# A change to a kernel

A Trainium2 kernel in Tile for eight cores. Each change is traced through the code before it is run; then its result is given, and at the end why.

## The reference

~~~python
import numpy as np
import jax
import jax.numpy as jnp
def _softmax(x, axis=-1):
    return jax.nn.softmax(x, axis=axis)
def _gelu(x):
    return jax.nn.gelu(x, approximate=True)
def _silu(x):
    return jax.nn.silu(x)
def _sigmoid(x):
    return jax.nn.sigmoid(x)
def _layernorm(x, axis=-1, eps=1e-05):
    m = jnp.mean(x, axis=axis, keepdims=True)
    v = jnp.var(x, axis=axis, keepdims=True)
    return (x - m) / jnp.sqrt(v + eps)
def _scatter_add(tgt, idx, src, axis=0):
    return tgt.at[idx].add(src)
def _segment_sum(src, seg, n):
    return jax.ops.segment_sum(src, seg, n)
kernel_name = 'mk_sandwich_d1_jaxref_r8_2447eb'
def setup_float32(seed: int=0):
    np.random.seed(seed)
    _w = jnp.asarray
    def _L0_attn_setup():
        import jax, jax.numpy as jnp
        import numpy as np
        EMBED_DIM = 256
        N_HEADS = 16
        HEAD_DIM = EMBED_DIM // N_HEADS
        B, T = (2, 256)
        def rope(x, pos):
            half = HEAD_DIM // 2
            freqs = 10000.0 ** (-jnp.arange(half, dtype=jnp.float32) / half)
            theta = pos[:, None].astype(jnp.float32) * freqs[None, :]
            sin = jnp.sin(theta)[None, None, :, :]
            cos = jnp.cos(theta)[None, None, :, :]
            x1 = x[..., 0::2]
            x2 = x[..., 1::2]
            return jnp.concatenate([x1 * cos - x2 * sin, x1 * sin + x2 * cos], axis=-1)
        key = jax.random.key(0)
        k1, k2, k3, k4, k5 = jax.random.split(key, 5)
        bound_qkv = 1.0 / np.sqrt(EMBED_DIM)
        return {'x': jax.random.normal(k1, (B, T, EMBED_DIM), dtype=jnp.float32), 'w_qkv': jax.random.uniform(k2, (3 * EMBED_DIM, EMBED_DIM), minval=-bound_qkv, maxval=bound_qkv), 'b_qkv': jax.random.uniform(k3, (3 * EMBED_DIM,), minval=-bound_qkv, maxval=bound_qkv), 'w_out': jax.random.uniform(k4, (EMBED_DIM, EMBED_DIM), minval=-bound_qkv, maxval=bound_qkv), 'b_out': jax.random.uniform(k5, (EMBED_DIM,), minval=-bound_qkv, maxval=bound_qkv)}
    _L0_attn_in = _L0_attn_setup()
    def _L0_ffn_setup():
        import jax, jax.numpy as jnp
        import numpy as np
        B, S, D, H = (4, 256, 256, 1024)
        def fwht(x):
            orig_shape = x.shape
            n = orig_shape[-1]
            x = x.reshape(-1, n)
            h = 1
            while h < n:
                xb = x.reshape(-1, n // (2 * h), 2, h)
                a = xb[:, :, 0, :]
                b = xb[:, :, 1, :]
                x = jnp.stack([a + b, a - b], axis=2).reshape(-1, n)
                h *= 2
            scale = jnp.asarray(1.0 / np.sqrt(n), dtype=x.dtype)
            return (x * scale).reshape(orig_shape)
        key = jax.random.key(0)
        kx, k1, k2, k3 = jax.random.split(key, 4)
        x = jax.random.normal(kx, (B, S, D), dtype=jnp.float32)
        W1 = jax.random.normal(k1, (H, D), dtype=jnp.float32) * (1.0 / np.sqrt(D))
        W2 = jax.random.normal(k2, (D, H), dtype=jnp.float32) * (1.0 / np.sqrt(H))
        W3 = jax.random.normal(k3, (H, D), dtype=jnp.float32) * (1.0 / np.sqrt(D))
        return {'x': x, 'W1': W1, 'W2': W2, 'W3': W3}
    _L0_ffn_in = _L0_ffn_setup()
    _d = {'L0_attn_x': _L0_attn_in['x'], 'L0_attn_w_qkv': _L0_attn_in['w_qkv'], 'L0_attn_b_qkv': _L0_attn_in['b_qkv'], 'L0_attn_w_out': _L0_attn_in['w_out'], 'L0_attn_b_out': _L0_attn_in['b_out'], 'L0_ffn_W1': _L0_ffn_in['W1'], 'L0_ffn_W2': _L0_ffn_in['W2'], 'L0_ffn_W3': _L0_ffn_in['W3']}
    _x0 = _d['L0_attn_x']
    _d['L0_attn_x'] = jax.random.normal(jax.random.fold_in(jax.random.key(0), 1), (4, 512, 256), dtype=_x0.dtype)
    del _x0
    return _d
def reference_float32(L0_attn_x, L0_attn_w_qkv, L0_attn_b_qkv, L0_attn_w_out, L0_attn_b_out, L0_ffn_W1, L0_ffn_W2, L0_ffn_W3):
    def _L0_attn_ref(x, w_qkv, b_qkv, w_out, b_out):
        import jax, jax.numpy as jnp
        import numpy as np
        EMBED_DIM = 256
        N_HEADS = 16
        HEAD_DIM = EMBED_DIM // N_HEADS
        B, T = (2, 256)
        def rope(x, pos):
            half = HEAD_DIM // 2
            freqs = 10000.0 ** (-jnp.arange(half, dtype=jnp.float32) / half)
            theta = pos[:, None].astype(jnp.float32) * freqs[None, :]
            sin = jnp.sin(theta)[None, None, :, :]
            cos = jnp.cos(theta)[None, None, :, :]
            x1 = x[..., 0::2]
            x2 = x[..., 1::2]
            return jnp.concatenate([x1 * cos - x2 * sin, x1 * sin + x2 * cos], axis=-1)
        Bn, Tn, D = x.shape
        qkv = x @ w_qkv.T + b_qkv
        q, k, v = jnp.split(qkv, 3, axis=-1)
        def reshape(t):
            return t.reshape(Bn, Tn, N_HEADS, HEAD_DIM).transpose(0, 2, 1, 3)
        q, k, v = map(reshape, (q, k, v))
        pos = jnp.arange(Tn)
        q = rope(q, pos)
        k = rope(k, pos)
        scale = HEAD_DIM ** (-0.5)
        attn = jnp.einsum('bhqd,bhkd->bhqk', q, k) * scale
        causal = jnp.triu(jnp.ones((Tn, Tn), dtype=bool), k=1)
        attn = jnp.where(causal[None, None], -jnp.inf, attn)
        attn = jax.nn.softmax(attn, axis=-1)
        out = jnp.einsum('bhqk,bhkd->bhqd', attn, v)
        out = out.transpose(0, 2, 1, 3).reshape(Bn, Tn, D)
        return out @ w_out.T + b_out
    def _L0_ffn_ref(x, W1, W2, W3):
        import jax, jax.numpy as jnp
        import numpy as np
        B, S, D, H = (4, 256, 256, 1024)
        def fwht(x):
            orig_shape = x.shape
            n = orig_shape[-1]
            x = x.reshape(-1, n)
            h = 1
            while h < n:
                xb = x.reshape(-1, n // (2 * h), 2, h)
                a = xb[:, :, 0, :]
                b = xb[:, :, 1, :]
                x = jnp.stack([a + b, a - b], axis=2).reshape(-1, n)
                h *= 2
            scale = jnp.asarray(1.0 / np.sqrt(n), dtype=x.dtype)
            return (x * scale).reshape(orig_shape)
        up_gate = jnp.einsum('bsd,hd->bsh', x, W1)
        up_lin = jnp.einsum('bsd,hd->bsh', x, W3)
        hidden = jax.nn.silu(up_gate) * up_lin
        hidden = fwht(hidden)
        out = jnp.einsum('bsh,dh->bsd', hidden, W2)
        return out
    x = L0_attn_x
    x = x + _layernorm(_L0_attn_ref(_layernorm(x, axis=-1), L0_attn_w_qkv, L0_attn_b_qkv, L0_attn_w_out, L0_attn_b_out), axis=-1)
    x = x + _layernorm(_L0_ffn_ref(_layernorm(x, axis=-1), L0_ffn_W1, L0_ffn_W2, L0_ffn_W3), axis=-1)
    return x
_drawn_inputs = setup_float32
def setup_float32(seed=0):
    import zlib
    import numpy as np
    out = dict(_drawn_inputs(seed))
    spreads = {}
    factors = {}
    for name, (base, spread) in spreads.items():
        noise = np.random.default_rng([zlib.crc32(name.encode()), seed]).standard_normal(out[name].shape)
        drawn = base * np.exp(spread * noise) if base else spread * noise
        out[name] = jnp.asarray(drawn.astype(out[name].dtype))
    for name, factor in factors.items():
        out[name] = (out[name] * factor).astype(out[name].dtype)
    return out
def setup_inputs():
    return {k: jnp.asarray(v).astype(jnp.bfloat16) for k, v in setup_float32(0).items()}
def reference(**inputs):
    out = reference_float32(**{k: v.astype(jnp.float32) for k, v in inputs.items()})
    return jax.tree.map(lambda v: v.astype(jnp.bfloat16), out)
~~~

## The kernel

This version passes the check below.

~~~python
from contextlib import ExitStack
import numpy as np
import ml_dtypes
import concourse.bass as bass
import concourse.tile as tile
from concourse import mybir
from concourse.replica_groups import (
    PhysicalAddress,
    get_dma_mask_from_physical,
    logical_to_physical_core_id,
)
BF = mybir.dt.bfloat16
F32 = mybir.dt.float32
ACT = mybir.ActivationFunctionType
ALU = mybir.AluOpType
NP_BF = ml_dtypes.bfloat16
EPS = 1e-5
def input_shard_spec():
    return {
        "L0_attn_x": (("core_a", "core_b"), None, None),
        "L0_ffn_W1": (("core_a", "core_b", "hbm"), None),
        "L0_ffn_W2": (("core_a", "core_b", "hbm"), None),
        "L0_ffn_W3": (("core_a", "core_b", "hbm"), None),
    }
C_ID, C_R, C_H, C_ONE, C_I32 = 0, 128, 256, 384, 448
N_CA = 448 + 8 * 256
B_MASK, B_SEL, B_CS = 0, 128, 192
N_CB = 192 + 1024
def _had(n):
    had = np.array([[1.0]])
    while had.shape[0] < n:
        had = np.block([[had, had], [had, -had]])
    return had
def _const_a():
    a = np.zeros((128, N_CA), np.float32)
    a[:, C_ID:C_ID + 128] = np.eye(128)
    for i in range(64):
        a[2 * i + 1, C_R + 2 * i] = -1.0
        a[2 * i, C_R + 2 * i + 1] = 1.0
    a[:, C_H:C_H + 128] = _had(128) / 32.0
    a[:, C_ONE:C_ONE + 16] = 1.0
    a[:, C_ONE + 48:C_ONE + 64] = 1.0
    h8 = _had(8)
    for s in range(8):
        for o in range(8):
            a[:32, C_I32 + s * 256 + o * 32:C_I32 + s * 256 + (o + 1) * 32] = h8[o, s] * np.eye(32)
    return a.astype(NP_BF)
def _rope(pos):
    freqs = 10000.0 ** (-np.arange(8, dtype=np.float64) / 8)
    th = freqs[(np.arange(128) % 16) // 2][:, None] * pos[None, :]
    return np.cos(th), np.sin(th)
def _const_cs():
    c, s = _rope(np.arange(512.0))
    return np.concatenate([c, s], axis=1).astype(NP_BF)
def _const_b():
    out = np.zeros((2, 128, N_CB), np.float32)
    for p in range(2):
        c, s_ = _rope(2.0 * np.arange(256) + p)
        odd = (np.arange(128) // 16) % 2
        for T in range(2):
            for v in range(2):
                for s, tab in enumerate((c, s_)):
                    o = B_CS + T * 512 + v * 256 + s * 128
                    out[p, :, o:o + 128] = tab[:, T * 128:(T + 1) * 128] * (odd == v)[:, None]
        m = np.arange(128)[:, None] <= 2 * np.arange(64)[None, :] + p
        out[p, :, B_MASK:B_MASK + 64] = m
        out[p, :, B_MASK + 64:B_MASK + 128] = m
        for i in range(64):
            out[p, 2 * i + p, B_SEL + i] = 1.0
    return out.astype(NP_BF)
def _const_m():
    out = np.zeros((2, 128, 1040), np.float32)
    for p in range(2):
        out[p, :, 1024:] = np.arange(128)[:, None] // 32 == (np.arange(16)[None, :] % 8) // 2
        for T in range(2):
            out[p, :, T * 512:(T + 1) * 512] = np.where(np.arange(512)[None, :] <= 256 * T + 2 * np.arange(128)[:, None] + p, 0.0, -1e30)
    return out
def kernel(tc, ins, outs):
    nc = tc.nc
    x, wqkv, bqkv = ins["L0_attn_x"], ins["L0_attn_w_qkv"], ins["L0_attn_b_qkv"]
    wout, bout = ins["L0_attn_w_out"], ins["L0_attn_b_out"]
    w1, w2, w3 = ins["L0_ffn_W1"], ins["L0_ffn_W2"], ins["L0_ffn_W3"]
    out = outs[0]
    ca_d = nc.inline_tensor(_const_a(), name="const_a")
    cs_d = nc.inline_tensor(_const_cs(), name="const_cs")
    cb_d = nc.inline_tensor(_const_b(), name="const_b")
    cm_d = nc.inline_tensor(_const_m(), name="const_m")
    GROUPS = [list(range(8))]
    E = mybir.EngineType
    ALL = {E.PE, E.Activation, E.DVE, E.Pool, E.SP}
    with ExitStack() as st:
        sb = st.enter_context(tc.sbuf_pool(name="sb", bufs=1))
        wk = st.enter_context(tc.sbuf_pool(name="wk", bufs=2))
        ps = st.enter_context(tc.psum_pool(name="ps", bufs=1))
        manual = ExitStack()
        manual.enter_context(tc.manual_schedule(engines=ALL))
        def psS(dt=F32, shape=(128, 2, 512)):
            return ps.tile(list(shape), dt, name="psS", tag="S", bufs=2)
        def psB(dt=F32, shape=(128, 512)):
            return ps.tile(list(shape), dt, name="psB", tag="B", bufs=4)
        xk = sb.tile([128, 4, 256], BF, name="xk")
        xs = x[0, :, :].rearrange("(t p) d -> p t d", p=128)
        ca = sb.tile([128, C_I32], BF, name="ca")
        ca8 = sb.tile([32, 2048], BF, name="ca8")
        cb = sb.tile([128, N_CB], BF, name="cb")
        cs = sb.tile([128, 2, 512], BF, name="cs")
        brow = sb.tile([128, 512], BF, name="brow")
        bqk = sb.tile([128, 512], BF, name="bqk")
        bcol = sb.tile([128, 2], BF, name="bcol")
        w13 = sb.tile([128, 2, 256], BF, name="w13")
        w2c = sb.tile([32, 1024], BF, name="w2c")
        wo = sb.tile([128, 2, 256], BF, name="wo")
        borow = sb.tile([1, 256], BF, name="borow")
        xr = sb.tile([128, 2, 256], BF, name="xr")
        csv = cs_d[:, :].rearrange("p (s t) -> p s t", s=2)
        wqv = wqkv[:, :].rearrange("(two g f) d -> f g two d", f=128, g=2)
        wq = sb.tile([128, 2, 2, 256], BF, name="wq")
        wv = sb.tile([128, 2, 256], BF, name="wv")
        nc.gpsimd.memset(brow[:], 0.0)
        nc.gpsimd.memset(bqk[:], 0.0)
        nc.sync.dma_start(out=xk[:, 0:2, :], in_=xs[:, 0:2, :])
        nc.scalar.dma_start(out=ca[:, 0:256], in_=ca_d[:, 0:256])
        nc.scalar.dma_start(out=wq[:, 0, :, :], in_=wqv[:, 0, 0:2, :])
        nc.scalar.dma_start(out=wq[:, 1, :, :], in_=wqv[:, 1, 0:2, :])
        nc.scalar.preload_act_table_set("natural_log_exp_and_others")
        pid = nc.sync.partition_id()
        par = pid % 2
        cbp = cb_d[bass.ds(par, 1), :, :].rearrange("o p c -> (o p) c")
        nc.sync.dma_start(out=cb[:, 0:B_CS + 512], in_=cbp[:, 0:B_CS + 512])
        nc.sync.dma_start(out=brow[0:1, :], in_=bqkv[0:512].rearrange("(o f) -> o f", o=1))
        nc.sync.dma_start(out=cs[:, :, 0:256], in_=csv[:, :, 0:256])
        nc.sync.dma_start(out=xk[:, 2:4, :], in_=xs[:, 2:4, :])
        nc.sync.dma_start(out=w13[:, 0, :], in_=w1[:, :])
        nc.sync.dma_start(out=w13[:, 1, :], in_=w3[:, :])
        nc.sync.dma_start(out=w2c[:], in_=w2[:, :])
        nc.sync.dma_start(out=ca8[:], in_=ca_d[0:32, C_I32:])
        nc.sync.dma_start(out=wv[:], in_=wqkv[512:768, :].rearrange("(r f) d -> f r d", f=128))
        nc.sync.dma_start(out=ca[:, 256:C_I32], in_=ca_d[:, 256:C_I32])
        nc.sync.dma_start(out=cs[:, :, 256:512], in_=csv[:, :, 256:512])
        nc.sync.dma_start(out=cb[:, B_CS + 512:], in_=cbp[:, B_CS + 512:])
        nc.sync.dma_start(out=wo[:], in_=wout[:, :].rearrange("(r f) d -> f r d", f=128))
        nc.sync.dma_start(out=borow[:], in_=bout[:].rearrange("(o f) -> o f", o=1))
        cm = sb.tile([128, 1040], F32, name="cm")
        with nc.allow_non_contiguous_dma(reason="small bias columns"):
            nc.sync.dma_start(out=bcol[:], in_=bqkv[512:768].rearrange("(r f) -> f r", f=128))
        nc.sync.dma_start(
            out=xr[:],
            in_=x[0, :, :].rearrange("(T q two) d -> q T two d", T=2, q=128, two=2)[:, :, bass.ds(par, 1), :].rearrange("q T o d -> q T (o d)"),
        )
        nc.sync.dma_start(out=cm[:], in_=cm_d[bass.ds(par, 1), :, :].rearrange("o p c -> (o p) c"))
        ident = ca[:, C_ID:C_ID + 128]
        warm = sb.tile([128, 512], BF, name="warm")
        nc.vector.memset(warm[:], 0.0)
        onerow = sb.tile([128, 256], BF, name="onerow")
        nc.vector.memset(onerow[:], 1.0)
        eps_t = sb.tile([128, 1], F32, name="eps_t")
        nc.vector.memset(eps_t[:], EPS)
        vp = sb.tile([128, 4, 16, 32], BF, name="vp")
        nc.gpsimd.memset(vp[:], 0.0)
        mhalf = sb.tile([128, 2], F32, name="mhalf")
        nc.gpsimd.memset(mhalf[:], -0.5)
        def warm_pe(n, p=None):
            p = psB() if p is None else p
            for _ in range(n):
                nc.tensor.matmul(p[:], warm[:, 0:128], warm[:], start=True, stop=True)
        def warm_s(n, cnt):
            for i in range(cnt):
                nc.tensor.matmul(pS[n][:, i % 2, 448:512], warm[:, 0:128], warm[:, 0:64], start=True, stop=True)
        def ln_rstd(mv, n, name):
            rs = wk.tile([128, n], F32, name="rs_" + name)
            nc.gpsimd.tensor_scalar(rs[:], mv[:, :, 1], EPS, None, ALU.add)
            nc.gpsimd.tensor_tensor(rs[:], rs[:], mhalf[:, 0:n], ALU.pow)
            return rs
        def ln_bn(src_list, name, between=lambda: None):
            n = len(src_list)
            stt = wk.tile([128, n, 6], F32, name="bst_" + name)
            mv = wk.tile([128, n, 2], F32, name="mv_" + name)
            for i, s in enumerate(src_list):
                nc.vector.bn_stats(stt[:, i, :], s)
            between()
            for i in range(n):
                nc.vector.bn_aggr(mv[:, i, :], stt[:, i, :])
            return mv
        def ln_rstd_act(mv, n, name):
            lnv = wk.tile([128, n], F32, name="lnv_" + name)
            nc.scalar.activation(lnv[:], mv[:, :, 1], ACT.Ln, bias=eps_t[:])
            rs = wk.tile([128, n], F32, name="rs_" + name)
            nc.scalar.activation(rs[:], lnv[:], ACT.Exp, scale=-0.5)
            return rs
        wT = sb.tile([128, 2, 2, 2, 256], BF, name="wT")
        def prep_wqk_mm(g):
            pw = psS(F32, (128, 2, 2, 256))
            for k in range(2):
                for w in range(2):
                    nc.tensor.matmul(pw[:, k, w, :], wq[:, g, w, k * 128:(k + 1) * 128], ca[:, C_ID:C_ID + 256], start=True, stop=True)
            return pw
        wvT = sb.tile([128, 2, 256], BF, name="wvT")
        def prep_bias():
            pr = lambda ap, o: ap.rearrange("p (f two) -> p f two", two=2)[:, :, o]
            nc.gpsimd.tensor_scalar(pr(bqk[0:1, :], 0), pr(brow[0:1, :], 1), -1.0, None, ALU.mult)
            nc.gpsimd.tensor_copy(pr(bqk[0:1, :], 1), pr(brow[0:1, :], 0))
        def brw(s, r):
            return (brow, bqk)[s][:, r * 128:(r + 1) * 128]
        xT = sb.tile([128, 2, 4, 192], BF, name="xT")
        idsel = cb[:, B_SEL:B_SEL + 64]
        def front_xh(T, mv, rs):
            xh = wk.tile([128, 2, 256], BF, name="xh", tag="xh")
            for i in range(2):
                nc.vector.tensor_scalar(xh[:, i, :], xk[:, 2 * T + i, :], mv[:, i, 0:1], rs[:, i:i + 1], ALU.subtract, ALU.mult)
            return xh
        def front_xT_mm(xh, i, p):
            for k in range(2):
                nc.tensor.matmul(p[:, k, 0:128], xh[:, i, k * 128:(k + 1) * 128], ident, start=True, stop=True)
                nc.tensor.matmul(p[:, k, 128:192], xh[:, i, k * 128:(k + 1) * 128], idsel, start=True, stop=True)
            return p
        kT = sb.tile([128, 2, 512], BF, name="kT")
        qT = sb.tile([128, 2, 2, 256], BF, name="qT")
        csO = [cb[:, B_CS + T * 512:B_CS + (T + 1) * 512].rearrange("p (v s t) -> p v s t", v=2, s=2) for T in range(2)]
        def q_mm(T, g, p):
            for s in range(2):
                nc.tensor.matmul(p[:, s, :], brw(s, g), onerow[:, 0:128], start=True, stop=False)
                for k in range(2):
                    nc.tensor.matmul(p[:, s, :], wT[:, g, k, 0, s * 128:(s + 1) * 128], xT[:, k, 2 * T:2 * T + 2, 128:192], start=False, stop=(k == 1))
            return p
        def q_rope1(T, g, p):
            tq = wk.tile([128, 2, 2, 128], BF, name="tq", tag="tq")
            nc.vector.tensor_tensor(tq[:], p[:].unsqueeze(1).to_broadcast([128, 2, 2, 128]), csO[T], ALU.mult)
            return tq
        def q_rope2(T, g, tq, eng):
            eng.tensor_tensor(qT[:, g, :, T * 128:(T + 1) * 128], tq[:, :, 0, :], tq[:, :, 1, :], ALU.add)
        def k_mm(T, g, p):
            for s in range(2):
                nc.tensor.matmul(p[:, s, :], brw(s, 2 + g), onerow[:], start=True, stop=False)
                for k in range(2):
                    nc.tensor.matmul(p[:, s, :], wT[:, g, k, 1, s * 128:(s + 1) * 128], xT[:, k, 2 * T:2 * T + 2, 0:128], start=False, stop=(k == 1))
            return p
        def k_rope1(T, g, p):
            tk = wk.tile([128, 2, 256], BF, name="tk", tag="tk")
            nc.vector.tensor_tensor(tk[:], p[:], cs[:, :, T * 256:(T + 1) * 256], ALU.mult)
            return tk
        def k_rope2(T, g, tk, eng):
            eng.tensor_tensor(kT[:, g, T * 256:(T + 1) * 256], tk[:, 0, :], tk[:, 1, :], ALU.add)
        def v_mm(T, p):
            for i in range(2):
                for k in range(2):
                    nc.tensor.matmul(p[:, i, :], xT[:, k, 2 * T + i, 0:128], wvT[:, k, :], start=(k == 0), stop=(k == 1))
            return p
        def v_copy(T, p):
            for v in range(2):
                nc.scalar.copy(
                    vp[:, 2 * T:2 * T + 2, :, :].rearrange("p t (h v) c -> p t h v c", v=2)[:, :, :, v, 16 * v:16 * v + 16],
                    p[:].rearrange("p t (h v c) -> p t h v c", v=2, c=16)[:, :, :, v, :],
                )
        mask2 = cb[:, B_MASK:B_MASK + 128]
        aT = sb.tile([128, 2, 256], BF, name="aT")
        onesv = [ca[:, C_ONE:C_ONE + 32], ca[:, C_ONE + 32:C_ONE + 64]]
        BLK = (
            ((1, 64, 64, 0), (0, 0, 128, 64)),
            ((0, 128, 128, 0), (1, 128, 128, 128), (3, 192, 64, 256), (2, 128, 128, 320)),
        )
        PVO = ((0, 1), (0, 1, 2, 3))
        def scores(T, g, v, pS, ip, base):
            for kt, q0, n, off in BLK[T]:
                for ii in range(2):
                    i = 2 * ip + ii
                    sl = slice(32 * i, 32 * i + 32)
                    nc.tensor.matmul(pS[:, ii, base + off:base + off + n], kT[sl, g, kt * 128:(kt + 1) * 128], qT[sl, g, v, q0:q0 + n], start=True, stop=True, tile_position=(32 * i, 0))
        def pv(T, g, v, po, pl, ips, pts, base, first, last, ws=(0, 1)):
            blks = {b[0]: b for b in BLK[T]}
            for kt in PVO[T]:
                _, q0, n, off = blks[kt]
                qs = slice(q0 - 128 * T, q0 - 128 * T + n)
                for w in ws:
                    for ip, p in zip(ips, pts):
                        for ii in range(2):
                            i = 2 * ip + ii
                            sl = slice(32 * i, 32 * i + 32)
                            h = g * 8 + 2 * i + v
                            f, l = first and kt == PVO[T][0], last and kt == PVO[T][-1]
                            lhs = (vp[:, kt, h, :], onesv[v])[w]
                            nc.tensor.matmul((po, pl)[w][sl, qs], lhs, p[:, ii, base + off:base + off + n], start=f, stop=l, tile_position=(0, 32 * i))
        rls = {}
        LIM = 40.0
        okt = sb.tile([128, 8, 128], BF, name="okt")
        nok = [0]
        def s_check(lnl, n, eng=nc.gpsimd):
            for op, lim in ((ALU.is_ge, -LIM), (ALU.is_le, LIM)):
                eng.tensor_scalar(okt[:, nok[0]:nok[0] + n, :], lnl[:], lim, None, op)
                nok[0] += n
        flag = sb.tile([1, 1], mybir.dt.int32, name="flag")
        okc = sb.tile([128, 1], BF, name="okc")
        pc = []
        def flag_bank():
            pc.append(psB(F32, (128, 512)))
        def s_flag1():
            for i in range(8):
                nc.tensor.matmul(pc[0][:, 0:1], okt[:, i, :], onerow[:, 0:1], start=(i == 0), stop=(i == 7))
        def warm_f(cnt):
            for i in range(cnt):
                nc.tensor.matmul(pc[0][:], warm[:, 0:128], warm[:], start=True, stop=True)
        def s_flag2():
            nc.vector.tensor_scalar(okc[:], pc[0][:, 0:1], 1024.0, None, ALU.is_equal)
        def s_flag3():
            nc.tensor.matmul(pc[0][0:1, 1:2], okc[:], onerow[:, 0:1], start=True, stop=True)
        def s_flag4():
            nc.vector.tensor_scalar(flag[:], pc[0][0:1, 1:2], 128.0, None, ALU.not_equal)
        def s_load(engines):
            return nc.values_load(flag[:], engines=engines, skip_runtime_bounds_check_because="the value only chooses a branch")
        def accs(T, w, g0, g1):
            if T == 0:
                if 0 not in acc:
                    acc[0] = psB(F32, (128, 2, 2, 128))
                return acc[0][:, "ol".index(w), g0:g1, :]
            if w not in acc:
                acc[w] = psB(F32, (128, 2, 128))
            return acc[w][:, g0:g1, :]
        def acc1(T, w, g):
            return accs(T, w, g, g + 1).rearrange("p o c -> p (o c)")
        def norm_l(T, g0, g1):
            n = g1 - g0
            lnl = wk.tile([128, n, 128], F32, name="lnl", tag="lnl")
            nc.scalar.activation(lnl[:], accs(T, "l", g0, g1), ACT.Ln)
            rl = rls[T, g0] = wk.tile([128, n, 128], F32, name="rl", tag="rl")
            nc.scalar.activation(rl[:], lnl[:], ACT.Exp, scale=-1.0)
            return lnl, n
        def norm_a(T, g0, g1):
            nc.vector.tensor_tensor(aT[:, g0:g1, T * 128:(T + 1) * 128], accs(T, "o", g0, g1), rls[T, g0][:], ALU.mult)
        STEPS = [(0, g, None, ip) for g in range(2) for ip in range(2)] + [(1, g, v, ip) for g in range(2) for v in range(2) for ip in range(2)]
        pS, pt, acc = {}, {}, {}
        def s_mm(n):
            T, g, v, ip = STEPS[n]
            pS[n] = psS()
            if T == 0:
                for v in range(2):
                    scores(0, g, v, pS[n], ip, 192 * v)
            else:
                scores(1, g, v, pS[n], ip, 0)
                warm_s(n, 2 if n > 8 else 0)
        def s_exp(n):
            T, g, v, ip = STEPS[n]
            w = 384 if T == 0 else 448
            p = pt[n] = wk.tile([128, 2, w], BF, name=f"pt{T}", tag=f"pt{T}", bufs=4 + 4 * T)
            nc.scalar.activation(p[:], pS[n][:, :, 0:w], ACT.Exp, scale=0.25)
        def s_mask(n, eng):
            T, g, v, ip = STEPS[n]
            p = pt[n]
            if T == 0:
                m = p[:].rearrange("p i (v c) -> p (i v) c", v=2)[:, :, 0:128]
                eng.tensor_tensor(m, m, mask2.unsqueeze(1).to_broadcast([128, 4, 128]), ALU.mult)
            else:
                eng.tensor_tensor(p[:, :, 256:384], p[:, :, 256:384], mask2.unsqueeze(1).to_broadcast([128, 2, 128]), ALU.mult)
        def s_pv1(n):
            T, g, v, ip = STEPS[n]
            po, pl = (acc1(T, w, g) for w in "ol")
            pv(1, g, v, po, pl, [ip], [pt[n]], 0, v == 0, v == 1)
        def s_pv2(n):
            T, g, v, ip = STEPS[n]
            po, pl = (acc1(T, w, g) for w in "ol")
            two = [pt[n - 1], pt[n]]
            if T == 0:
                for w in range(2):
                    for v in range(2):
                        pv(0, g, v, po, pl, [0, 1], two, 192 * v, v == 0, v == 1, (w,))
            else:
                pv(1, g, v, po, pl, [0, 1], two, 0, v == 0, v == 1)
        mine = sb.tile([128, 512], BF, name="mine")
        mine2 = sb.tile([128, 256], BF, name="mine2")
        every = sb.tile([128, 8, 512], BF, name="every")
        every2 = sb.tile([128, 8, 256], BF, name="every2")
        def prep_tr():
            p = psB(BF, (128, 1024))
            for k in range(2):
                for w in range(2):
                    c = k * 256 + w * 128
                    nc.tensor.transpose(p[:, c:c + 128], w13[:, w, k * 128:(k + 1) * 128], ident)
            for k in range(2):
                for r in range(2):
                    c = 512 + k * 256 + r * 128
                    nc.tensor.transpose(p[:, c:c + 128], wv[:, r, k * 128:(k + 1) * 128], ident)
            return p
        def prep_w2(pu, lo, hi):
            for s in range(lo, hi):
                nc.tensor.matmul(pu[:, 0, :], w2c[:, s * 128:(s + 1) * 128], ca8[:, s * 256:(s + 1) * 256], start=(s == 0), stop=(s == 7))
        def prep_w2b(u2, pu):
            nc.tensor.matmul(pu[:, 1, :], ca[:, C_H:C_H + 128], u2[:], start=True, stop=True)
        share = {}
        def share_start():
            share["st"] = ExitStack()
            cc = share["cc"] = share["st"].enter_context(tc.collective(replica_groups=GROUPS, shared_outs=[every[:], every2[:]], sems=2))
            share["inc"] = cc.remote_dma_broadcast_einops(every[:], mine[:], remote_sem=cc.sems[0], repeat="R p f -> S p R f")
        def share_second():
            cc = share["cc"]
            share["inc2"] = cc.remote_dma_broadcast_einops(every2[:], mine2[:], remote_sem=cc.sems[1], repeat="R p f -> S p R f")
        def share_wait():
            cc = share["cc"]
            cc.wait_inc(cc.sems[0], share["inc"], acquire=[every[:]])
        def share_wait2():
            cc = share["cc"]
            cc.wait_inc(cc.sems[1], share["inc2"], acquire=[every2[:]])
            share["st"].close()
        woT = sb.tile([128, 2, 256], BF, name="woT")
        brow2 = sb.tile([1, 256], BF, name="brow2")
        def prep_wo():
            p = psB(BF, (128, 2, 256))
            for k in range(2):
                for r in range(2):
                    nc.tensor.transpose(p[:, k, r * 128:(r + 1) * 128], wo[:, r, k * 128:(k + 1) * 128], ident)
            return p
        def prep_bo():
            pb = psB(F32, (1, 256))
            for k in range(2):
                nc.tensor.matmul(pb[:], bcol[:, k:k + 1], woT[:, k, :], start=(k == 0), stop=(k == 1))
            return pb
        x1 = sb.tile([128, 2, 256], F32, name="x1")
        fin = sb.tile([128, 2, 256], BF, name="fin")
        xmv = sb.tile([128, 2, 2], F32, name="xmv")
        vxe = sb.tile([128, 2], F32, name="vxe")
        xrc = sb.tile([128, 2, 256], F32, name="xrc")
        def res_bn():
            stt = wk.tile([128, 2, 6], F32, name="bst_x")
            for T in range(2):
                nc.vector.bn_stats(stt[:, T, :], xr[:, T, :])
            for T in range(2):
                nc.vector.bn_aggr(xmv[:, T, :], stt[:, T, :])
        def res_c():
            nc.gpsimd.tensor_scalar(vxe[:], xmv[:, :, 1], EPS, None, ALU.add)
            for T in range(2):
                nc.gpsimd.tensor_scalar(xrc[:, T, :], xr[:, T, :], xmv[:, T, 0:1], 2.0 / 256, ALU.subtract, ALU.mult)
        class Chain:
            def __init__(c, T):
                c.T = T
                c.pd = None
                c.zT = sb.tile([128, 2, 128], BF, name=f"zT{T}")
                c.hid = sb.tile([128, 8, 128], BF, name=f"hid{T}")
            def rstd(c, mv, name):
                name = f"{name}{c.T}"
                return ln_rstd_act(mv, 1, name) if name == "l41" else ln_rstd(mv, 1, name)
            def a_mm0(c):
                c.py = psB(F32, (128, 256))
                nc.tensor.matmul(c.py[:], onerow[0:1, 0:128], brow2[:], start=True, stop=False)
            def a_mm(c):
                sl = slice(c.T * 128, (c.T + 1) * 128)
                for k in range(2):
                    nc.tensor.matmul(c.py[:], aT[:, k, sl], woT[:, k, :], start=False, stop=(k == 1))
            def a_bn(c, *between):
                between = list(between) + [lambda: None] * 5
                u = c.u = wk.tile([128, 6], F32, name="u", tag="u")
                c.mv = ln_bn([c.py[:]], f"l2{c.T}", between[0])
                between[1]()
                nc.vector.tensor_scalar(u[:, 0:1], c.mv[:, 0, 1:2], EPS, None, ALU.add)
                c.rs = wk.tile([128, 1], F32, name="rs2", tag="rs2")
                nc.gpsimd.tensor_tensor(c.rs[:], u[:, 0:1], mhalf[:, 0:1], ALU.pow)
                between[2]()
                nc.vector.reciprocal(u[:, 1:2], u[:, 0:1])
                between[3]()
                nc.vector.tensor_scalar(u[:, 2:3], u[:, 1:2], c.mv[:, 0, 1:2], vxe[:, c.T:c.T + 1], ALU.mult, ALU.add)
                between[4]()
            def a_cov(c):
                scr = wk.tile([128, 256], F32, name="scr", tag="scr")
                nc.vector.scalar_tensor_tensor(scr[:], c.py[:], 1.0, xrc[:, c.T, :], ALU.mult, ALU.mult, accum_out=c.u[:, 3:4])
            def a_yc(c):
                c.yc = wk.tile([128, 256], F32, name="yc", tag="yc")
                nc.vector.tensor_scalar(c.yc[:], c.py[:], c.mv[:, 0, 0:1], None, ALU.subtract)
            def b_x(c):
                nc.vector.scalar_tensor_tensor(x1[:, c.T, :], c.yc[:], c.rs[:], xr[:, c.T, :], ALU.mult, ALU.add)
            def b_rs(c):
                u = c.u
                nc.vector.tensor_scalar(u[:, 4:5], c.rs[:], u[:, 3:4], u[:, 2:3], ALU.mult, ALU.add)
                c.rs3 = wk.tile([128, 1], F32, name="rs3", tag="rs3")
                nc.gpsimd.tensor_tensor(c.rs3[:], u[:, 4:5], mhalf[:, 0:1], ALU.pow)
            def c_z(c):
                c.z = wk.tile([128, 256], BF, name="z", tag="z")
                nc.vector.tensor_scalar(c.z[:], x1[:, c.T, :], xmv[:, c.T, 0:1], c.rs3[:], ALU.subtract, ALU.mult)
            def c_t(c):
                c.c_t1()
                c.c_t2()
            def c_t1(c):
                pz = c.pz = psB(BF, (128, 2, 128))
                for k in range(2):
                    nc.tensor.transpose(pz[:, k, :], c.z[:, k * 128:(k + 1) * 128], ident)
            def c_t2(c):
                nc.vector.tensor_copy(c.zT[:], c.pz[:])
                c.pg, c.sg = {}, {}
            def f_mm(c, jp, spare=True):
                pg = psS(F32, (128, 2, 2, 256))[:, :, :, 0:128] if spare and jp < 2 - c.T else psB(F32, (128, 2, 2, 128))
                c.pg[jp] = pg
                for w in range(2):
                    for jj in range(2):
                        for k in range(2):
                            o = k * 256 + w * 128
                            nc.tensor.matmul(pg[:, w, jj, :], every[:, 2 * jp + jj, o:o + 128], c.zT[:, k, :], start=(k == 0), stop=(k == 1))
                c.sg[jp] = wk.tile([128, 2, 128], BF, name="sg", tag="sg", bufs=4)
                nc.scalar.activation(c.sg[jp][:], pg[:, 0, :, :], ACT.Silu)
            def f_mul(c, jp):
                nc.vector.tensor_tensor(c.hid[:, 2 * jp:2 * jp + 2, :], c.pg[jp][:, 1, :, :], c.sg[jp][:], ALU.mult)
            def d_mm(c, lo=0, hi=8):
                if c.pd is None:
                    c.pd = psB(F32, (128, 256))[:] if c.T else psS(F32, (128, 4, 256))[:, 0, :]
                for j in range(lo, hi):
                    nc.tensor.matmul(c.pd, c.hid[:, j, :], every2[:, :, j * 32:(j + 1) * 32], start=(j == 0), stop=(j == 7))
            def d_bn(c):
                c.mv = ln_bn([c.pd], f"l4{c.T}")
                c.rs = c.rstd(c.mv, "l4")
                c.yc = wk.tile([128, 256], F32, name="yc", tag="yc")
                nc.vector.tensor_scalar(c.yc[:], c.pd, c.mv[:, 0, 0:1], None, ALU.subtract)
            def e(c):
                nc.vector.scalar_tensor_tensor(fin[:, c.T, :], c.yc[:], c.rs[:], x1[:, c.T, :], ALU.mult, ALU.add)
        def exact():
            att = sb.tile([128, 512], BF, name="att")
            qf = sb.tile([128, 128], BF, name="qf")
            sf = sb.tile([128, 512], F32, name="sf")
            ef = sb.tile([128, 512], F32, name="ef")
            eb = sb.tile([128, 512], BF, name="eb")
            eT = sb.tile([128, 4, 128], BF, name="eT")
            mx = sb.tile([128, 4], F32, name="mx")
            qv = qT[:].rearrange("p g v t -> p (g v) t")
            vv = vp[:].rearrange("p t h c -> p t (h c)")
            with tc.For_i(0, 32) as th:
                T, h = th // 16, th % 16
                g, v = h // 8, h % 2
                nc.vector.tensor_scalar(qf[:], qv[:, bass.ds(g * 2 + v, 1), bass.ds(T * 128, 128)].rearrange("p o t -> p (o t)"), cm[:, bass.ds(h + 1024, 1)], None, ALU.mult)
                pf = psB()
                nc.tensor.matmul(pf[:], qf[:], kT[:, bass.ds(g, 1), :].rearrange("p o t -> p (o t)"), start=True, stop=True)
                nc.vector.tensor_tensor(sf[:], pf[:], cm[:, bass.ds(T * 512, 512)], ALU.add)
                nc.vector.reduce_max(mx[:, 0:1], sf[:], axis=mybir.AxisListType.X)
                nc.vector.tensor_scalar(mx[:, 1:2], mx[:, 0:1], -0.25, None, ALU.mult)
                nc.scalar.activation(ef[:], sf[:], ACT.Exp, bias=mx[:, 1:2], scale=0.25)
                nc.vector.reduce_sum(mx[:, 2:3], ef[:], axis=mybir.AxisListType.X)
                nc.vector.reciprocal(mx[:, 3:4], mx[:, 2:3])
                nc.vector.tensor_scalar(eb[:], ef[:], mx[:, 3:4], None, ALU.mult)
                pe = psB(BF, (128, 4, 128))
                for kt in range(4):
                    nc.tensor.transpose(pe[:, kt, :], eb[:, kt * 128:(kt + 1) * 128], ident)
                nc.vector.tensor_copy(eT[:], pe[:])
                po = psB(F32, (128, 16))
                for kt in range(4):
                    nc.tensor.matmul(po[:], eT[:, kt, :], vv[:, kt, bass.ds(h * 32 + v * 16, 16)], start=(kt == 0), stop=(kt == 3))
                nc.vector.tensor_copy(att[:, bass.ds(T * 256 + h * 16, 16)], po[:])
            for T in range(2):
                pa = psB(BF, (128, 2, 128))
                for g in range(2):
                    nc.tensor.transpose(pa[:, g, :], att[:, T * 256 + g * 128:T * 256 + (g + 1) * 128], ident)
                nc.vector.tensor_copy(aT[:, :, T * 128:(T + 1) * 128], pa[:])
            for c in (c0, c1):
                c.a_mm0()
                c.a_mm()
                c.a_bn()
                c.a_cov()
                c.a_yc()
                c.b_rs()
                c.b_x()
                c.c_z()
                c.c_t()
            for jp in range(4):
                c0.f_mm(jp, False)
                c0.f_mul(jp)
        fin_all = sb.tile([128, 4, 2, 2, 256], BF, name="fin_all")
        ov = out[:, :, :].rearrange("b (T q two) d -> q b T two d", T=2, q=128, two=2)
        gather = ExitStack()
        def gather_start():
            return gather.enter_context(tc.collective(replica_groups=GROUPS, shared_outs=[fin_all[:]], sems=2))
        def send(T):
            for arm in tc.SwitchCoreId([E.Pool]):
                rank = arm.logical % 8
                node = arm.pa.node_id
                if rank:
                    dst = logical_to_physical_core_id(arm.logical - rank, node)
                    pa = PhysicalAddress.from_phys(dst, node_id=node)
                    cc.remote_dma(
                        fin_all[:, rank // 2, T, rank % 2, :],
                        fin[:, T, :],
                        remote_sem=cc.sems[T],
                        pid=pa.pnc,
                        routing_id=pa.rid,
                        dma_engine_mask=get_dma_mask_from_physical(arm.pa.phys, dst),
                    )
        def collect(T):
            for arm in tc.SwitchCoreId([E.Pool, E.SP, E.Activation] if T else [E.Pool, E.SP]):
                rank = arm.logical % 8
                node = arm.pa.node_id
                if rank == 0:
                    dst = logical_to_physical_core_id(arm.logical, node)
                    total = 0
                    for r in range(1, 8):
                        src = logical_to_physical_core_id(arm.logical + r, node)
                        total += bin(get_dma_mask_from_physical(src, dst)).count("1")
                    if T == 0:
                        cc.wait_entry_barrier(synchronizes=[fin_all[:]])
                    else:
                        nc.sync.dma_start(out=ov[:, 0, :, 0, :], in_=fin[:])
                    cc.wait_inc(cc.sems[T], total, acquire=[fin_all[:, :, T, :, :]])
                    nc.sync.dma_start(out=ov[:, 1:4, T, :, :].rearrange("q b p d -> q b (p d)"), in_=fin_all[:, 1:4, T, :, :].rearrange("q b p d -> q b (p d)"))
                    eng = nc.scalar if T else nc.sync
                    eng.dma_start(out=ov[:, 0, T, 1, :], in_=fin_all[:, 0, T, 1, :])
        V = nc.vector
        G = nc.gpsimd
        warm_pe(6)
        mv0 = ln_bn([xk[:, 0, :], xk[:, 1, :]], "l10")
        rs0 = ln_rstd_act(mv0, 2, "l10")
        pw0 = prep_wqk_mm(0)
        nc.scalar.copy(wT[:, 0, 0, :, :], pw0[:, 0, :, :])
        nc.scalar.copy(wT[:, 0, 1, :, :], pw0[:, 1, :, :])
        prep_bias()
        xh0 = front_xh(0, mv0, rs0)
        px0 = front_xT_mm(xh0, 0, psB(F32, (128, 2, 192)))
        px1 = front_xT_mm(xh0, 1, psB(F32, (128, 2, 192)))
        V.tensor_copy(xT[:, :, 0, :], px0[:])
        nc.scalar.copy(xT[:, :, 1, :], px1[:])
        pw1 = prep_wqk_mm(1)
        nc.scalar.copy(wT[:, 1, 0, :, :], pw1[:, 0, :, :])
        nc.scalar.copy(wT[:, 1, 1, :, :], pw1[:, 1, :, :])
        mv1 = ln_bn([xk[:, 2, :], xk[:, 3, :]], "l11")
        rs1 = ln_rstd(mv1, 2, "l11")
        pk = k_mm(0, 0, psB(F32, (128, 2, 256)))
        pq = q_mm(0, 0, psB(F32, (128, 2, 128)))
        ptr = prep_tr()
        nc.scalar.copy(mine[:], ptr[:, 0:512])
        share_start()
        nc.scalar.copy(wvT[:], ptr[:, 512:1024].rearrange("p (k f) -> p k f", k=2))
        tk = k_rope1(0, 0, pk)
        tq = q_rope1(0, 0, pq)
        k_rope2(0, 0, tk, V)
        q_rope2(0, 0, tq, V)
        pk1 = k_mm(0, 1, psB(F32, (128, 2, 256)))
        pq1 = q_mm(0, 1, psB(F32, (128, 2, 128)))
        xh1 = front_xh(1, mv1, rs1)
        s_mm(0)
        s_mm(1)
        warm_s(1, 6)
        tk1 = k_rope1(0, 1, pk1)
        tq1 = q_rope1(0, 1, pq1)
        s_exp(0)
        px2 = front_xT_mm(xh1, 0, psB(F32, (128, 2, 192)))
        px3 = front_xT_mm(xh1, 1, psB(F32, (128, 2, 192)))
        nc.scalar.copy(xT[:, :, 2, :], px2[:])
        nc.scalar.copy(xT[:, :, 3, :], px3[:])
        k_rope2(0, 1, tk1, V)
        q_rope2(0, 1, tq1, V)
        s_exp(1)
        pv0 = v_mm(0, psB(F32, (128, 2, 256)))
        pu = psB(F32, (128, 2, 256))
        prep_w2(pu, 0, 4)
        s_mask(0, V)
        s_mm(2)
        s_exp(2)
        pk = k_mm(1, 0, psB(F32, (128, 2, 256)))
        pq = q_mm(1, 0, psB(F32, (128, 2, 128)))
        s_mm(3)
        v_copy(0, pv0)
        s_mask(1, V)
        s_exp(3)
        pv1 = v_mm(1, psB(F32, (128, 2, 256)))
        pwo = prep_wo()
        prep_w2(pu, 4, 8)
        v_copy(1, pv1)
        tk = k_rope1(1, 0, pk)
        tq = q_rope1(1, 0, pq)
        k_rope2(1, 0, tk, V)
        q_rope2(1, 0, tq, V)
        s_mask(2, V)
        s_mask(3, V)
        V.tensor_copy(woT[:], pwo[:])
        u2 = wk.tile([128, 256], BF, name="u2", tag="u2", bufs=1)
        V.tensor_copy(u2[:], pu[:, 0, :])
        s_mm(4)
        s_exp(4)
        s_mm(5)
        pk1 = k_mm(1, 1, psB(F32, (128, 2, 256)))
        pq1 = q_mm(1, 1, psB(F32, (128, 2, 128)))
        s_exp(5)
        s_mask(4, G)
        s_mm(6)
        prep_w2b(u2, pu)
        tk1 = k_rope1(1, 1, pk1)
        tq1 = q_rope1(1, 1, pq1)
        k_rope2(1, 1, tk1, V)
        q_rope2(1, 1, tq1, V)
        s_exp(6)
        s_mask(5, G)
        s_mm(7)
        s_pv2(1)
        s_exp(7)
        V.tensor_copy(mine2[:], pu[:, 1, :])
        share_second()
        s_mask(6, V)
        s_mm(8)
        s_pv2(3)
        s_exp(8)
        lnl0 = norm_l(0, 0, 2)
        s_mask(7, V)
        s_pv2(5)
        res_bn()
        res_c()
        pb = prep_bo()
        V.tensor_tensor(brow2[:], pb[:], borow[:], ALU.add)
        s_mm(9)
        norm_a(0, 0, 2)
        s_exp(9)
        s_pv2(7)
        lnl1 = norm_l(1, 0, 1)
        s_mask(8, V)
        s_check(*lnl0, V)
        norm_a(1, 0, 1)
        c0, c1 = Chain(0), Chain(1)
        no = lambda: None
        def s_flag4_after():
            s_flag3()
            s_flag4()
        s_mm(10)
        c0.a_mm0()
        c0.a_mm()
        s_exp(10)
        s_mask(9, V)
        s_mm(11)
        s_pv2(9)
        s_exp(11)
        c0.a_bn(no, no, lambda: s_mask(10, V), no, lambda: s_mask(11, V))
        s_pv1(10)
        c0.a_cov()
        c0.b_rs()
        c0.a_yc()
        c0.b_x()
        s_pv1(11)
        lnl2 = norm_l(1, 1, 2)
        nc.scalar.preload_act_table_set("silu_and_others")
        c1.a_mm0()
        flag_bank()
        warm_f(3)
        norm_a(1, 1, 2)
        c0.c_z()
        s_check(*lnl1, V)
        s_check(*lnl2, V)
        c1.a_mm()
        c0.c_t1()
        s_flag1()
        c1.a_bn(c0.c_t2, s_flag2, c1.a_cov, s_flag4_after)
        c1.b_rs()
        c1.a_yc()
        share_wait()
        c0.f_mm(0)
        c1.b_x()
        c0.f_mm(1)
        c1.c_z()
        c0.f_mul(0)
        c0.f_mm(2)
        unsafe = s_load([E.PE, E.Activation, E.DVE, E.Pool, E.SP])
        c0.f_mm(3)
        share_wait2()
        c1.c_t1()
        c1.c_t2()
        c0.f_mul(1)
        c0.f_mul(2)
        c0.f_mul(3)
        manual.close()
        cc = gather_start()
        with tc.If(unsafe, preferred_fallthrough_block=True):
            exact()
        manual.enter_context(tc.manual_schedule(engines=ALL))
        c1.f_mm(0)
        c0.d_mm()
        c1.f_mm(1)
        c0.d_bn()
        c1.f_mm(2)
        c1.f_mul(0)
        c1.f_mm(3)
        nc.scalar.preload_act_table_set("natural_log_exp_and_others")
        c1.f_mul(1)
        c1.f_mul(2)
        c1.f_mul(3)
        c0.e()
        manual.close()
        send(0)
        collect(0)
        manual.enter_context(tc.manual_schedule(engines=ALL))
        c1.d_mm()
        c1.d_bn()
        c1.e()
        manual.close()
        send(1)
        collect(1)
        gather.close()
~~~

## The check

Each version is built for the chip and then run in the instruction-level simulator with its race detector on. The run must end, and the outputs must be finite and agree with the reference within bounds. A version can fail by a data race, a semaphore race, a deadlock, NaN or inf, wrong values, a read of memory that it has not written, or a refusal by the build. The simulator fills memory that was never written with NaN and refuses most reads of bytes that still belong to an earlier tile. Tile gives a tile its slot at its first write; tiles of one tag take their slots in the order in which the code first writes them, while other ready work may be reordered; a deadlock over slots is found when the kernel is built.

## Change 1, to the kernel above

~~~diff
--- before.py
+++ after.py
@@ -453,8 +453,8 @@
                 between[2]()
                 nc.vector.reciprocal(u[:, 1:2], u[:, 0:1])
                 between[3]()
+                between[4]()
                 nc.vector.tensor_scalar(u[:, 2:3], u[:, 1:2], c.mv[:, 0, 1:2], vxe[:, c.T:c.T + 1], ALU.mult, ALU.add)
-                between[4]()
             def a_cov(c):
                 scr = wk.tile([128, 256], F32, name="scr", tag="scr")
                 nc.vector.scalar_tensor_tensor(scr[:], c.py[:], 1.0, xrc[:, c.T, :], ALU.mult, ALU.mult, accum_out=c.u[:, 3:4])
@@ -515,6 +515,7 @@
             mx = sb.tile([128, 4], F32, name="mx")
             qv = qT[:].rearrange("p g v t -> p (g v) t")
             vv = vp[:].rearrange("p t h c -> p t (h c)")
+            warm_pe(9)
             with tc.For_i(0, 32) as th:
                 T, h = th // 16, th % 16
                 g, v = h // 8, h % 2
@@ -700,7 +701,6 @@
         lnl1 = norm_l(1, 0, 1)
         s_mask(8, V)
         s_check(*lnl0, V)
-        norm_a(1, 0, 1)
         c0, c1 = Chain(0), Chain(1)
         no = lambda: None
         def s_flag4_after():
@@ -710,16 +710,15 @@
         c0.a_mm0()
         c0.a_mm()
         s_exp(10)
-        s_mask(9, V)
         s_mm(11)
         s_pv2(9)
         s_exp(11)
-        c0.a_bn(no, no, lambda: s_mask(10, V), no, lambda: s_mask(11, V))
+        c0.a_bn(lambda: s_mask(9, V), lambda: norm_a(1, 0, 1), lambda: s_mask(10, V), c0.a_cov, lambda: s_mask(11, V))
         s_pv1(10)
-        c0.a_cov()
         c0.b_rs()
         c0.a_yc()
         c0.b_x()
+        s_check(*lnl1, V)
         s_pv1(11)
         lnl2 = norm_l(1, 1, 2)
         nc.scalar.preload_act_table_set("silu_and_others")
@@ -728,7 +727,6 @@
         warm_f(3)
         norm_a(1, 1, 2)
         c0.c_z()
-        s_check(*lnl1, V)
         s_check(*lnl2, V)
         c1.a_mm()
         c0.c_t1()
~~~

### Trace

1. Hunks, in order.
 - `a_bn`: `between[4]()` now runs before the write of `u[:, 2:3]`.
 - `exact()`: `warm_pe(9)` before the loop, taking one PSUM tile of tag B.
 - `norm_a(1, 0, 1)` leaves its place after `s_check(*lnl0, V)`.
 - `s_mask(9, V)` leaves its place before `s_mm(11)`. `c0.a_bn` now gets `s_mask(9, V)`, `norm_a(1, 0, 1)`, `s_mask(10, V)`, `c0.a_cov`, `s_mask(11, V)`. The later `c0.a_cov()` is gone.
 - `s_check(*lnl1, V)` moves up, before `s_pv1(11)`.

2. The `between[4]` move. For c1 four callbacks are given, so index 4 is the padding lambda and nothing changes. For c0, index 4 is `s_mask(11, V)`, which touches `pt[11]` and never `u`. `u[:, 2:3]` still gets `u[:, 1:2]` from the reciprocal. `b_rs`, its reader, comes after `a_bn`. Harmless.

3. `c0.a_cov` as `between[3]`. It reads `c.py`, complete after `c0.a_mm()`, and `xrc`, written by `res_c()` long before. It writes `u[:, 3:4]`; `c.u` is bound on the first lines of `a_bn`. Its operands are one PSUM tensor and one SBUF tensor, as before. `b_rs` reads column 3 later.

4. `warm_pe(9)`. `p = psB()` is 128 x 512 F32, 2048 bytes, one bank. Its operands `warm[:, 0:128]` and `warm[:]` were set to 0.0 at the start. Could the four B slots be exhausted? Before the `If`, the B tiles `pg[2]` and `pg[3]` of c0 have been read by `c0.f_mul(2)` and `c0.f_mul(3)`; both `py` tiles and `pc[0]` have had their last readers. The warm tile has no reader after its nine matmuls, so its slot frees for `pf`, `pe`, `po`. No cycle shows.

5. `norm_a(1, 0, 1)` reads `acc["o"][:, 0, :]` and `rls[1, 0]`. It now follows `s_pv2(9)`, whose matmuls write `acc["o"][:, 1, :]` in the same bank with `start=True`. Does that erase group 0? By the Trainium skill's PSUM page, the first matmul of a group clears written-bits over the bank and leaves data alone; group 0 finished at `s_pv2(7)`. Bank-level dependencies make the DVE read wait for pv 9 and make `s_pv1(10)` wait for the read. Its result in `aT[:, 0:1, 128:256]` is read by `c1.a_mm()`, still later. Tag rl has two slots; the third tile (in `norm_l(1, 1, 2)`) takes the slot of `rls[0, 0]`, already consumed. The values survive.

6. `s_check(*lnl1, V)`: counts run 0..3 for lnl0 (n=2, twice), 4..5 for lnl1, 6..7 for lnl2. All eight planes of `okt` are filled before `s_flag1`. Tag lnl has two slots, and lnl0 was read before lnl2 is first written.

7. `s_mask(9, V)`. STEPS: 0-3 are T=0; 4-7 are T=1, g=0; 8 is (1,1,0,0), 9 is (1,1,0,1), 10 and 11 are v=1. Code order is now `s_exp(9)`, ..., `s_exp(10)`, `s_mm(11)`, `s_pv2(9)`, `s_exp(11)`, then `c0.a_bn(...)`, where the mask of 9 runs after `bn_stats`. Who reads `pt[9]`? `two = [pt[n - 1], pt[n]]` in `s_pv2(9)` reads `pt[8]` and `pt[9]`; nothing reads `pt[9]` later. Does any line mask step 9 earlier? `s_mask(8, V)` multiplies `pt[8]` only. So pv 9 takes the raw exponentials, and the mask becomes a later write that the tracked order holds until pv 9 has read. It is ordered, hence no race, but too late.

8. Effect. `s_mask` for T=1 covers `p[:, :, 256:384]`: kt 3 with queries 192..255 and the first 64 queries of kt 2. Unmasked, these let queries see future keys in 256..383 or 384..511. Heads h = 8 + 2*i with i = 2, 3 are hit: 12 and 14, in both numerator and denominator. Up to about 127 extra keys join some 257 to 511 legal ones. That shifts two of sixteen head outputs by tens of percent for second-half queries; the layernorm after attention rescales the result to unit size, so the error reaches `x1` at roughly a tenth. The values stay finite, and the logarithms of the sums stay within LIM, so the exact branch does not repair it.

9. Queue cycle? DVE's mask 9 waits for pv 9, which waits for `s_exp(9)` and earlier PE work; none waits for that mask. `s_pv1(10)` waits for mask 10, which follows on DVE. No deadlock.

10. Weighing: the late mask of step 9 is certain on every schedule and gives finite wrong outputs. Every other place closes. The forecast is wrong values.

Verdict before the run: it gives wrong values (chance of passing: 4 in 100).

### Result

The version gave wrong values.

~~~text
AssertionError: relative error 3.394595e-02 > 2e-2
assert 0.033945945068738013 < 0.02
~~~

## Trying a fix

Steps 7 and 8 found this fault: `s_mask(9, V)` follows `s_pv2(9)`, the only reader of `pt[9]`, so future keys enter heads 12 and 14. The message's relative error 3.394595e-02 against 2e-2 fits that. The mask must precede `s_pv2(9)` on DVE.

~~~diff
--- before.py
+++ after.py
@@ -711,8 +711,9 @@
         c0.a_mm()
         s_exp(10)
+        s_mask(9, V)
         s_mm(11)
         s_pv2(9)
         s_exp(11)
-        c0.a_bn(lambda: s_mask(9, V), lambda: norm_a(1, 0, 1), lambda: s_mask(10, V), c0.a_cov, lambda: s_mask(11, V))
+        c0.a_bn(no, lambda: norm_a(1, 0, 1), lambda: s_mask(10, V), c0.a_cov, lambda: s_mask(11, V))
         s_pv1(10)
         c0.b_rs()
~~~

With the mask written before `s_pv2(9)` is issued, its matmuls read the masked `pt[9]`, and masks 10 and 11 still precede their own readers. The later `norm_a(1, 0, 1)` reads group 0 after group 1's start, which clears bits and not data, as `norm_a(0, 0, 2)` already does with `acc[0]`. No tile or PSUM slot is added. The remaining risk is a second fault in the moved DVE work that the wrong values hid; it looks small. Chance of passing: 95 in 100.

The patched version passed the check.

The pass bears out the cause. The patch cures the fault and gives up one part of the change, mask 9 as a callback; the rest passed together, and the patched version was not run on a chip. Two phrases are too strong. "The only reader of `pt[9]`": the mask reads it too, in place. "On DVE": Pool would serve, as for `pt[4]`. Directly before `s_pv2(9)` is another place.

## Why change 1 failed

The rule comes from the code: a value must be masked, in program order, before the matmul that consumes it. Tile keeps the order it is given for conflicting tracked accesses, even a wrong one. Before the change, `s_mask(9, V)` before `s_mm(11)` protected these lines. A chip would be harmed likewise (not run), since the same data flow computes a wrong softmax.

The trace in hindsight. The forecast was right. Step 7 decided it, by listing who masks and who reads `pt[9]`; step 8 gives the heads and blocks correctly.

One phrase is false, step 7: "nothing reads `pt[9]` later". The late `s_mask(9, V)` itself reads it in place; it is the product that has no reader.

Step 8's "tens of percent" and "roughly a tenth" are estimates that no run measured: the message gives one relative error for the whole output. The failing run ended with finite values and no deadlock, as steps 8 and 9 held. The patched version passed with the later `norm_a(1, 0, 1)` and the earlier `c0.a_cov` in place, which agrees with steps 3 and 5.

To carry over. When a mask or other in-place update is moved into a callback list, find each consumer that needs the updated values in the expanded call order and check that the update still precedes it.
